# A change to a kernel

A Trainium2 kernel in raw Bass. Each change is traced through the code before it is run; then its result is given, and at the end why.

## The inputs

From the reference program:

~~~python
kernel_name = 'mk_flamingo_gated_d2_seqx_r8_74b1d4'
~~~

The reference program's inputs, by name, type and shape:

~~~text
x: float32 [4, 256, 256]
itok_BxS_13_99985: int32 [4, 256]
ctx_2048: float32 [4, 256, 256]
g_xattn: float32 [2]
g_ffn: float32 [2]
L0_ffn_w_gate: float32 [1024, 256]
L0_ffn_w_up: float32 [1024, 256]
L0_ffn_w_down: float32 [256, 1024]
L1_xattn_Wq: float32 [256, 2048]
L1_xattn_Wk: float32 [256, 2048]
L1_xattn_Wv: float32 [256, 2048]
L1_xattn_Wo: float32 [2048, 256]
L1_ffn_gate_w: float32 [32, 256]
L1_ffn_gate_bias: float32 [32]
L1_ffn_fc1_w: float32 [128, 256]
L1_ffn_fc2_w: float32 [256, 128]
L1_ffn_w1: float32 [32, 128, 128]
L1_ffn_w2: float32 [32, 128, 128]
L1_ffn_shared_up_w: float32 [512, 256]
L1_ffn_shared_down_w: float32 [256, 512]
~~~

## The kernel

This version passes the check below. Parts that the changes do not touch are left out, as marked.

~~~python
import concourse.bass as bass
from concourse import mybir
from contextlib import ExitStack
def flamingo_two_layer_kernel(nc, x, ids, ctx_t, g_xattn, g_ffn, w_gate_t, w_up_t, w_down_t,
                              w_blocks, w_tail, gate_w_t, gate_bias, fc1_t, fc2_t, ident_in, had_in, cw_scratch, k_scratch, v_scratch, out, batches):
    F32, F32R, BF16, I32 = mybir.dt.float32, mybir.dt.float32r, mybir.dt.bfloat16, mybir.dt.int32
    ALU, ACT, AX = mybir.AluOpType, mybir.ActivationFunctionType, mybir.AxisListType
    P = 128
    T, D = x.shape
    NB = batches
    S = T // NB
    NT = T // P
# ... lines 13 to 36 left out
    with ctx:
# ... lines 38 to 41 left out
        xr = sb("xr", [P, NT, D])
# ... lines 43 to 50 left out
        st = sb("st", [P, NT, 6])
# ... lines 52 to 67 left out
        before = sb("before", [P, NGRP, NGRP])
# ... lines 69 to 105 left out
        am2 = sb("am2", [P, 2, 4], F32, region)
# ... lines 107 to 193 left out
        ps = ctx.enter_context(nc.psum_tensor("ps", [P, 8, 512], F32))
# ... lines 195 to 205 left out
        dve_step, pool_step = sem("dve_step"), sem("pool_step")
# ... lines 207 to 222 left out
        had_filled, s2_ready, q2_done, q2_clipped = sem("had_filled"), sem("s2_ready"), sem("q2_done"), sem("q2_clipped")
        q2T_filled, q2T_done, y1_filled, y1_taken = sem("q2T_filled"), sem("q2T_done"), sem("y1_filled"), sem("y1_taken")
        small_split = sem("small_split")
        blk_hi_done, blk_done = sem("blk_hi_done"), sem("blk_done")
        kv_filled, kv_taken = sem("kv_filled"), sem("kv_taken")
        kv_hi_done, kv_split = sem("kv_hi_done"), sem("kv_split")
        k_hi_done, k_done, v_hi_done, v_done = sem("k_hi_done"), sem("k_done"), sem("v_hi_done"), sem("v_done")
        q_filled, q_hi_done, q_done = sem("q_filled"), sem("q_hi_done"), sem("q_done")
        s_filled, max_done, exp_done, rsum_done, probs_done = (
            sem("s_filled"), sem("max_done"), sem("exp_done"), sem("rsum_done"), sem("probs_done"))
        p_filled, p_hi_done, p_done = sem("p_filled"), sem("p_hi_done"), sem("p_done")
        o_filled, o_hi_done, o_done = sem("o_filled"), sem("o_hi_done"), sem("o_done")
        y2_filled, y2_taken = sem("y2_filled"), sem("y2_taken")
        logit_filled, logit_exp = sem("logit_filled"), sem("logit_exp")
        xl_filled, xl_hi_done, xl_done = sem("xl_filled"), sem("xl_hi_done"), sem("xl_done")
        su_filled, su_relu, su_hi_done, su_taken, s_done = (
            sem("su_filled"), sem("su_relu"), sem("su_hi_done"), sem("su_taken"), sem("s_done"))
        sd_added = sem("sd_added")
        ln_counted, ln_ready = sem("ln_counted"), sem("ln_ready")
        sc_done, sbias_done, gtop_done, masked_done, left_done, wsel_done, wden_done = (
            sem("sc_done"), sem("sbias_done"), sem("gtop_done"), sem("masked_done"), sem("left_done"), sem("wsel_done"), sem("wden_done"))
        cw_ready, cwT_filled, cwT_done = sem("cw_ready"), sem("cwT_filled"), sem("cwT_done")
        up_filled, root_done, e_hi_done, e_sq_done, down_done = (
            sem("up_filled"), sem("root_done"), sem("e_hi_done"), sem("e_sq_done"), sem("down_done"))
        low_by_pool, low_by_dve = sem("low_by_pool"), sem("low_by_dve")
        yl_done, y4_filled, y4_taken = sem("yl_done"), sem("y4_filled"), sem("y4_taken")
        block = ctx.enter_context(nc.Block())
        Q_BANK, S_BANK, P_BANK, O_BANK, Y_BANK = [0, 1], [2, 3], [4, 5], 1, [6, 7]
        Y0_PAIR = [6, 0, 2, 6, 0, 2, 6, 0]
        UP_BANK = [2, 3, 4, 5]
        BLOCKS = [("K", 0), ("V", 0), ("Q", 0), ("O", 0), ("K", 1), ("V", 1), ("K", 2), ("Q", 1), ("V", 2), ("O", 1), ("Q", 2),
                  ("K", 3), ("O", 2), ("V", 3), ("Q", 3), ("V", 0), ("O", 3), ("K", 1), ("V", 1), ("K", 2), ("V", 2),
                  ("K", 3), ("V", 3), ("S", 0), ("D", 0)] + [("E", q) for q in range(E // 4)]
        STEP_OF_BLOCK = {0: 10, 1: 11, 2: 12, 3: 13, 4: 14, 5: 15, 6: 16, 7: 17, 9: 18, 11: 19, 13: 20, 15: 21, 17: 22,
                         22: 23, 24: 24, 27: 25, 30: 26, 31: 27}
        UNIT_OF_BLOCK = {0: 28, 6: 29, 9: 30, 12: 31, 16: 32}
        TASK_IN_STEP = {"m6": ("M", 0), "e6": ("M", 1), "e22": ("N", 0), "m23": ("N", 1), "e23": ("L", 0), "m24": ("X", 0),
                        "e24": ("U", 0), "m25": ("U", 1), "e25": ("U", 2), "m26": ("U", 3), "e30": ("C", 0)}
        TASK_IN_UNIT = {6: ("N", 0), 8: ("N", 1), 10: ("L", 0), 11: ("X", 0), 13: ("U", 0), 15: ("U", 1), 17: ("U", 2), 19: ("U", 3),
                        23: ("C", 0)}
        SHARED_DOWN = {3: (0, 0), 4: (0, 1), 5: (0, 2), 9: (0, 3), 61: (1, 0), 62: (1, 1), 63: (1, 2)}
        def result_at(n):
            return (0, slice(0, D)) if n == NT - 1 else (Y_BANK[n % GN // 2], slice(n % 2 * D, (n % 2 + 1) * D))
        def low_on_pool(i):
            return i in (1, 3, 6, 8, 10, 12, 27, 29, 31) if i < E else i % 3 == 1
        def lows(i, on_pool):
            return sum(low_on_pool(k) == on_pool for k in range(i + 1))
        UNITS, SLOT, SLOT_ENDS = [], {}, {}
        for j, (kind, quad) in enumerate(BLOCKS):
            if kind in "KV":
                SLOT[j] = len(SLOT) % 2
                again = (kind, quad) in BLOCKS[:j]
                halves = [0, 1] if (kind, quad) == ("K", 0) else [1] if again else [0]
                UNITS += [(kind, quad, n, g, j) for g in halves for n in range(4)]
                SLOT_ENDS[j] = len(UNITS)
        NF = len(UNITS)
        FILLS = {"a11": 1, "y2": 1, "y6": 4, "u0": 2, "g1": 1, "u1": 3, "f0": 3, "g2": 1, "f1": 2, "d4": 0, "d5": 1, "c6": 1, "d6": 2}
        FRONT_UNITS = sum(FILLS.values())
        slots = [at + str(u) for u in range(NU) for at in "me" if at + str(u) not in TASK_IN_STEP]
        for key in slots[:NF - FRONT_UNITS]:
            FILLS[key] = 1
        FILL_AT = {}
        for key, n in FILLS.items():
            FILL_AT[key] = range(sum(map(len, FILL_AT.values())), sum(map(len, FILL_AT.values())) + n)
        def fills(key):
            return FILL_AT.get(key, ())
        def fill_bank(k):
            if k in FILL_AT["y2"] or k in FILL_AT["y6"]:
                return 4 + k % 2
            if k < FRONT_UNITS:
                return k % 2
            key = slots[k - FRONT_UNITS]
            return 5 if key == "e0" else 1 if key[0] == "m" else 0
        def units_of(u, what):
            g, quad = u // NH, u % NH // 4
            return [k for k, (kind, q, n, half, j) in enumerate(UNITS)
                    if kind == what and q == quad and half == g and (kind == "V" or n == u % 4)]
        def is_raw(u, what):
            return units_of(u, what)[0] < FRONT_UNITS
        def raws(u, what):
# ... lines 303 to 315 stand in the diff
                    if u.lower() + str(i - behind) in FILLS:
                        FFN.append(("W", u.lower() + str(i - behind)))
        FFN += [("C", NT - 1), ("P", 0), ("P", 1), ("D", NT - 1)]
        pair_of, user_before, last_user = {}, {}, {}
        free = [4, 2, 6]
        for u in FFN:
            if u == ("W", "f1"):
                free.insert(0, 0)
            elif u == ("W", "d4"):
                free.remove(0)
            elif u[0] not in "DWP":
                pair_of[u] = free.pop(0)
                free.append(pair_of[u])
                user_before[u] = last_user.get(pair_of[u])
                last_user[pair_of[u]] = u
        def block_parts(j):
            kind, quad = BLOCKS[j]
            if kind == "Q":
                return wq_hi[quad], wq_lo[quad]
            if kind == "O":
                return wo_hi[quad], wo_lo[quad]
            if kind in "KV":
                return kv_w_hi[SLOT[j]], kv_w_lo[SLOT[j]]
            if kind == "S":
                return kv_w_hi[1], kv_w_lo[1]
            if kind == "D":
                return wq_hi[0], wq_lo[0]
            return ((wq_hi[1], wq_lo[1]), (wq_hi[2], wq_lo[2]), (wo_hi[2], wo_lo[2]), (wq_hi[3], wq_lo[3]), (kv_w_hi[0], kv_w_lo[0]),
                    (wo_hi[3], wo_lo[3]), (ex_hi[0], ex_lo[0]), (ex_hi[1], ex_lo[1]))[quad]
        @block.sync
        def _(sp):
            sp.dma_start(xr[:, 0:GN, :], x[0:GT, :].rearrange("(n p) d -> p n d", p=P)).then_inc(ld_x[0], 16)
            def load_context(g):
                s = slice(g * GT, (g + 1) * GT)
                sp.dma_start(cT_raw[:, :, s], ctx_t[:, s].rearrange("(c p) n -> p c n", p=P)).then_inc(ld_ctx[g], 16)
            load_context(0)
            sp.dma_start(eye[:, :], ident_in).then_inc(ld_const, 16)
            load_context(1)
            sp.dma_start(xr[:, GN:NT, :], x[GT:T, :].rearrange("(n p) d -> p n d", p=P)).then_inc(ld_x[1], 16)
            sp.dma_start(ids_row[:, :], ids.rearrange("(a t) -> a t", a=1).broadcast_to([P, T])).then_inc(ld_ids, 16)
            sp.dma_start(ids_col[:, :], ids.rearrange("(n p) -> p n", p=P),
                         allow_slow_non_contiguous=True).then_inc(ld_ids, 16)
            sp.dma_start(gl[:, 0:2], g_xattn.rearrange("(a t) -> a t", a=1).broadcast_to([P, 2])).then_inc(ld_gates, 16)
            sp.dma_start(gl[:, 2:4], g_ffn.rearrange("(a t) -> a t", a=1).broadcast_to([P, 2])).then_inc(ld_gates, 16)
            for i, (w, c) in enumerate(((w_gate_t, DC), (w_up_t, DC), (w_down_t, IC))):
                sp.dma_start(wraw[i][:, :].rearrange("p (c n) -> p c n", c=c),
                             w.rearrange("(c p) n -> p c n", p=P)).then_inc(ld_w[i], 16)
            def load_block(j):
                kind, quad = BLOCKS[j]
                if j >= 2:
                    sp.wait_ge(blk_done, j - 1)
                src = w_blocks["KVQO".index(kind), quad] if kind in "KVQO" else w_tail["SDE".index(kind) + quad]
                sp.dma_start(blk_raw[j % 2][:, :], src).then_inc(ld_blk[j % 2], 16)
            load_block(0)
            load_block(1)
            sp.dma_start(had_raw[:, :, :], had_in).then_inc(ld_had, 16)
            sp.dma_start(fc1_raw[:, :, :], fc1_t.rearrange("(c p) n -> p c n", p=P)).then_inc(ld_small, 16)
            sp.dma_start(gw_raw[:, :, :], gate_w_t.rearrange("(c p) n -> p c n", p=P)).then_inc(ld_small, 16)
            sp.dma_start(fc2[:, :], fc2_t).then_inc(ld_small, 16)
            sp.dma_start(gbias[:, :], gate_bias.rearrange("(a t) -> a t", a=1).broadcast_to([P, E])).then_inc(ld_small, 16)
            def store(key):
                for k in fills(key):
                    kind, quad, n, g, j = UNITS[k]
                    raw = k < FRONT_UNITS
                    sp.wait_ge(kv_taken if raw else kv_split, k + 1 if raw else k + 1 - FRONT_UNITS)
                    for part, src in ((1, kv_out[k % 4]),) if raw else ((0, kv_hi[k % 4]), (1, kv_out[k % 4])):
                        src = src[:, :].bitcast(F32)
                        if kind == "K":
                            dst = k_scratch[g, 4 * quad + n, :, part, :]
                        else:
                            dst = v_scratch[g, 4 * quad:4 * quad + 4, :, part, n, :].rearrange("h p d -> p h d")
                            src = src.rearrange("p (h d) -> p h d", h=4)
                        sp.dma_start(dst, src).then_inc(kv_stored[k % 4], 16)
            def load_head(u, what):
                last = units_of(u, what)[-1]
                for b in range(4):
                    sp.wait_ge(kv_stored[b], 16 * stores_into(b, last))
                if what == "K":
                    hl, src, ld = k_hl[u % 2], k_scratch[u // NH, u % NH], ld_k
                    if u >= 2:
# ... lines 396 to 437 left out
            for u in range(NU):
# ... lines 439 to 446 left out
                if TASK_IN_STEP.get("e" + str(u)) == ("C", 0):
# ... lines 448 to 450 left out
            def store_out(g, n0, n1):
                t0, t1 = g * GN + n0, g * GN + n1
                sp.wait_ge(y4_taken, t1)
                sp.dma_start(out[t0 * P:t1 * P, :].rearrange("(n p) d -> p n d", p=P), xr[:, t0:t1, :]).then_inc(out_stored, 16)
# ... lines 455 to 467 left out
        def _(pool):
            steps = [0]
            def own(ins):
                steps[0] += 1
                ins.then_inc(pool_step, 1)
                pool.wait_ge(pool_step, steps[0])
# ... lines 474 to 493 left out
            for i in range(3):
# ... lines 495 to 497 left out
                own(nc.gpsimd.tensor_scalar(wraw[i][:, :], wraw[i][:, :], wscale[:, i:i + 1], ROUND, ALU.mult, ALU.add))
                own(nc.gpsimd.tensor_scalar(wraw[i][:, :], wraw[i][:, :], ROUND + 1.0, ROUND - 1.0, ALU.min, ALU.max))
                nc.gpsimd.tensor_scalar(wq8[i][:, :], wraw[i][:, :], -ROUND, 1.0, ALU.add, ALU.mult).then_inc(w_ternary, 1)
# ... lines 501 to 513 left out
            for n in range(NT):
# ... lines 515 to 519 left out
                nc.gpsimd.tensor_tensor(fly[:, 0:half], src[:, 0:half], src[:, half:INTER], ALU.add)
# ... lines 521 to 524 left out
                nc.gpsimd.tensor_tensor(d[:, :, 0], f[:, :, 0], f[:, :, 1], ALU.add)
# ... lines 526 to 548 left out
            G = nc.gpsimd
            def newton(v, y, t):
                own(G.tensor_tensor(t, y, y, ALU.mult))
                own(G.tensor_tensor(t, t, v, ALU.mult))
                own(G.tensor_scalar(t, t, 0.5, -1.5, ALU.mult, ALU.add))
                return G.tensor_tensor(y, t, y, ALU.mult)
            def norm_factors(g, n):
# ... lines 556 to 558 left out
                own(G.tensor_scalar(v, mv[:, c, 1], LN_EPS, None, ALU.add))
                own(G.tensor_scalar(y.bitcast(I32), v.bitcast(I32), -0.5, RSQRT_GUESS, ALU.mult, ALU.add))
# ... lines 561 to 563 left out
            def biased(g):
                pool.wait_ge(sc_done, g + 1)
                G.tensor_tensor(sbias[:, :, :], sc[:, :, :], gbias[:, :].unsqueeze(1).to_broadcast([P, GN, E]), ALU.add)\
                    .then_inc(sbias_done, 1)
            def mask_groups(g):
                pool.wait_ge(gtop_done, g + 1)
                own(G.tensor_tensor(gscore[:, :, :].rearrange("p n q -> p (n q)"), gtop[:, :, 0], gtop[:, :, 1], ALU.add))
                other = gscore[:, :, :].unsqueeze(2).to_broadcast([P, GN, NGRP, NGRP])
                own_score = gscore[:, :, :].unsqueeze(3).to_broadcast([P, GN, NGRP, NGRP])
                own(G.tensor_tensor(cmp[:, :, :, :], other, own_score, ALU.subtract))
                own(G.tensor_scalar(eqs[:, :, :, :], cmp[:, :, :, :], 0.0, None, ALU.is_equal))
                G.tensor_scalar(cmp[:, :, :, :], cmp[:, :, :, :], 0.0, None, ALU.is_gt)
                own(G.tensor_tensor(eqs[:, :, :, :], eqs[:, :, :, :],
                                    before[:, :, :].unsqueeze(1).to_broadcast([P, GN, NGRP, NGRP]), ALU.mult))
                own(G.tensor_tensor(cmp[:, :, :, :], cmp[:, :, :, :], eqs[:, :, :, :], ALU.add))
                G.tensor_tensor(grank[:, :, :], cmp[:, :, :, 0], cmp[:, :, :, 1], ALU.add)
                own(G.tensor_tensor(gless[:, :, :], cmp[:, :, :, 2], cmp[:, :, :, 3], ALU.add))
                own(G.tensor_tensor(grank[:, :, :], grank[:, :, :], gless[:, :, :], ALU.add))
                own(G.tensor_scalar(gmask[:, :, :], grank[:, :, :], float(TOPG), None, ALU.is_lt))
                G.tensor_scalar(gless[:, :, :], gmask[:, :, :], 3.0e38, -3.0e38, ALU.mult, ALU.add)
# ... lines 584 to 587 left out
                own(G.tensor_tensor(by_group(masked), by_group(sbias), per_group(gmask), ALU.mult))
                G.tensor_tensor(by_group(masked), by_group(masked), per_group(gless), ALU.add).then_inc(masked_done, 1)
            cw_flat = cw[:, :, :].rearrange("p n e -> p (n e)")
            def choose(g):
                pool.wait_ge(left_done, g + 1)
                own(G.tensor_tensor(sel[:, :, :], masked[:, :, :], left[:, :, :], ALU.subtract))
                own(G.tensor_scalar(sel[:, :, :], sel[:, :, :], 0.0, None, ALU.is_gt))
                G.tensor_tensor(wsel[:, :, :], sel[:, :, :], sc[:, :, :], ALU.mult).then_inc(wsel_done, 1)
            def roots_begin(g):
                pool.wait_ge(wden_done, g + 1)
                own(G.tensor_tensor(cw[:, :, :], wsel[:, :, :], wden[:, :].unsqueeze(2).to_broadcast([P, GN, E]), ALU.mult))
                own(G.tensor_scalar(cwv[:, :], cw_flat, CW_LEAST, None, ALU.max))
                own(G.tensor_scalar(cwy[:, :].bitcast(I32), cwv[:, :].bitcast(I32), -0.5, RSQRT_GUESS, ALU.mult, ALU.add))
            def roots_step():
                own(newton(cwv[:, :], cwy[:, :], cwt[:, :]))
            def roots_end():
                G.tensor_tensor(cw_flat, cw_flat, cwy[:, :], ALU.mult).then_inc(cw_ready, 1)
# ... lines 605 to 668 left out
        def _(act):
# ... lines 670 to 729 left out
            def tokens_back(g):
                act.wait_ge(q1T_filled, g + 1)
                b = pair_of["Q", g]
# ... lines 733 to 745 left out
            for i in range(NT + 3):
                if i < NT:
                    act.wait_ge(gate_filled, i + 1)
                    b = pair_of["G", i]
# ... lines 750 to 757 left out
                if 0 <= i - 3 < NT:
                    act.wait_ge(q2T_filled, i - 2)
                    b = pair_of["C", i - 3]
                    nc.scalar.activation(q2T[:, :, :], ps[:, b:b + 2, :], ACT.Copy, bias=-ROUND).then_inc(q2T_done, 1)
                if 0 <= i - 1 < NT:
                    act.wait_ge(fT_filled, i)
                    b = pair_of["F", i - 1]
# ... lines 765 to 768 left out
                if 0 <= i - 2 < NT:
                    act.wait_ge(s2_ready, i - 1)
                    b = pair_of["H", i - 2]
                    nc.scalar.activation(q2[:, :], ps[:, b:b + 2, :], ACT.Copy,
                                         scale=am2[:, i % 2, 2:3], bias=ROUND).then_inc(q2_done, 1)
# ... lines 774 to 785 left out
                elif i == NT + 1:
                    take("c6")
                    norm_hi(1, 0, pair_of["N", 0])
# ... lines 789 to 827 left out
            def take_task(g, task, bank):
# ... lines 829 to 837 left out
                elif kind == "C":
# ... lines 839 to 895 left out
        def _(dve):
            steps = [0]
            V = nc.vector
            def own(ins):
                steps[0] += 1
                ins.then_inc(dve_step, 1)
                dve.wait_ge(dve_step, steps[0])
            def stats(n):
                return V.bn_stats(st[:, n, :], xr[:, n, :])
            def factors_begin(t0, t1):
# ... lines 906 to 909 left out
                own(V.tensor_scalar(v, mv[:, t0:t1, 1], LN_EPS, None, ALU.add))
                own(V.tensor_scalar(ln_i[:, t0:t1], v.bitcast(I32), 1, None, ALU.logical_shift_right))
                own(V.tensor_scalar(y.bitcast(I32), ln_i[:, t0:t1], -1.0, RSQRT_GUESS, ALU.mult, ALU.add))
# ... lines 913 to 921 left out
            def scaled(g):
                for n in range(g * GN, (g + 1) * GN):
                    last = V.tensor_scalar(h[:, n, :], xr[:, n, :], mv[:, n, 0:1], ln_y[:, n:n + 1], ALU.subtract, ALU.mult)
                return last
            def norm(g, counted=0):
                for n in range(g * GN + counted, (g + 1) * GN):
                    last = stats(n)
# ... lines 929 to 943 left out
            stats(GN)
            stats(GN + 1)
            for c, (hi_done, done) in enumerate(((first_hi_done, first_T_done), (hT_hi_done, hT_done))):
                dve.wait_ge(hi_done, 1)
                V.tensor_tensor(hT_lo[:, c, 0:GT], ps[:, 6 + c, :], hT_hi[:, c, 0:GT].bitcast(F32), ALU.subtract).then_inc(done, 1)
                if c == 0:
                    stats(GN + 2)
# ... lines 951 to 956 left out
            V.tensor_scalar(tgm[:, 0, :], ge_col[:, 0, :], -1.0, 1.0, ALU.mult, ALU.add)
# ... lines 958 to 987 left out
            def add_experts(tiles, counted=None):
                before = {}
                for e in range(NB):
                    for n in tiles:
                        if e == 0:
                            dve.wait_ge(y0_filled, n + 1)
                        else:
                            dve.wait_ge(dve_step, before[n])
                        ins = V.scalar_tensor_tensor(xr[:, n, :], ps[:, Y0_PAIR[n] + e // 2, (e % 2) * D:(e % 2 + 1) * D],
                                                     tgm[:, e, n:n + 1], xr[:, n, :], ALU.mult, ALU.add)
                        if e < NB - 1:
                            steps[0] += 1
                            before[n] = steps[0]
                            ins.then_inc(dve_step, 1)
                        else:
                            ins.then_inc(y0_taken, 1)
                    if e == 0 and counted is not None:
                        dve.wait_ge(y0_taken, counted + 1)
                        stats(counted)
            def quantise(g):
# ... lines 1008 to 1014 left out
                for n in range(GN):
                    last = V.tensor_scalar(qtok[:, n, :], h[:, g * GN + n, :], am_r[:, g * GN + n:g * GN + n + 1], ROUND,
                                           ALU.mult, ALU.add)
# ... lines 1018 to 1038 left out
                dve.wait_ge(exp_done, GB * u + b + 1)
                V.reciprocal(rsum[:, b, :], esum[:, b, :]).then_inc(rsum_done, 1)
            def add_attention(n):
                dve.wait_ge(y2_filled, n // 2 + 1)
                V.scalar_tensor_tensor(xr[:, n, :], ps[:, Y_BANK[n % GN // 2], (n % 2) * D:(n % 2 + 1) * D], tg[:, 1:2],
                                       xr[:, n, :], ALU.mult, ALU.add).then_inc(y2_taken, 1)
            def count(n):
                dve.wait_ge(y2_taken, n + 1)
                return stats(n)
            def aggregate(g):
                for n in range(g * GN, (g + 1) * GN):
                    last = V.bn_aggr(mv[:, n, :], st[:, n, :])
                last.then_inc(ln_counted, 1)
            def normalise(k, tiles):
                dve.wait_ge(ln_ready, k + tiles[0] // GN)
                for n in tiles:
                    last = V.tensor_scalar(h[:, n, :], xr[:, n, :], mv[:, n, 0:1], ln_y[:, n:n + 1], ALU.subtract, ALU.mult)
                return last
            def fill_low(key):
                for k in fills(key):
                    dve.wait_ge(kv_hi_done, k + 1 - FRONT_UNITS)
                    V.tensor_tensor(kv_out[k % 4][:, :], ps[:, fill_bank(k), :], kv_hi[k % 4][:, :].bitcast(F32),
                                    ALU.subtract).then_inc(kv_split, 1)
            def norm_chunk_low(g, c, bank, n):
                dve.wait_ge(hT_hi_done, n)
                s = slice(g * GT, (g + 1) * GT)
                V.tensor_tensor(hT_lo[:, c, s], ps[:, bank, :], hT_hi[:, c, s].bitcast(F32), ALU.subtract).then_inc(hT_done, 1)
            def latent_low(g, bank):
                dve.wait_ge(xl_hi_done, g + 1)
                V.tensor_tensor(xl_lo[g][:, :], ps[:, bank, :], xl_hi[g][:, :].bitcast(F32), ALU.subtract).then_inc(xl_done, 1)
            def shared_relu(n, bank):
                dve.wait_ge(su_filled, n + 1)
                if n >= 2:
                    dve.wait_ge(s_done, n - 1)
                elif n == 0:
                    for b in range(4):
                        dve.wait_ge(kv_stored[b], 16 * stores_into(b, NF - 1))
                V.tensor_scalar(s_sq[:, n % 2, :], ps[:, bank, :], 0.0, None, ALU.max).then_inc(su_relu, 1)
            def scores_of_experts(g):
                dve.wait_ge(logit_exp, g + 1)
                flat = sc[:, :, :].rearrange("p n e -> p (n e)")
                own(V.tensor_scalar(flat, flat, 1.0, None, ALU.add))
                V.reciprocal(flat, flat).then_inc(sc_done, 1)
            def best_of_groups(g, tiles):
                dve.wait_ge(sbias_done, g + 1)
                for n in tiles:
                    for q in range(NGRP):
                        last = V.max(gtop[:, n * NGRP + q, :], sbias[:, n, q * EG:(q + 1) * EG])
                return last
            def best_experts(g):
                dve.wait_ge(masked_done, g + 1)
                for n in range(GN):
                    last = V.max(top8[:, n, :], masked[:, n, :])
                own(last)
                for n in range(GN):
                    last = V.match_replace(left[:, n, :], top8[:, n, :], masked[:, n, :], -3.4e38)
                last.then_inc(left_done, 1)
            def weight_sum(g):
                dve.wait_ge(wsel_done, g + 1)
                own(V.tensor_reduce(wden[:, :], wsel[:, :, :], AX.X, ALU.add))
                own(V.reciprocal(wden[:, :], wden[:, :]))
                V.tensor_scalar(wden[:, :], wden[:, :], ROUTED_SCALE, None, ALU.mult).then_inc(wden_done, 1)
            def step_task_low(key):
                if key not in TASK_IN_STEP:
                    return
                kind, n = TASK_IN_STEP[key]
                bank = 1 if key[0] == "m" else 0
                if kind == "M":
                    norm_chunk_low(1, n, bank, 2 * NG + n)
                elif kind == "N":
                    norm_chunk_low(0, n, bank, 2 * NG + 2 + n)
                elif kind == "X":
                    latent_low(0, bank)
                elif kind == "U":
                    shared_relu(n, bank)
            for n in range(GN):
                add_experts([n], n - 1 if n else None)
            dve.wait_ge(y0_taken, GN)
            own(norm(0, GN - 1))
            quantise(0)
# ... lines 1119 to 1124 stand in the diff
                if i == NT + 2:
                    query_low(0)
                    query_low(1)
                if i < NT:
                    b = pair_of["U", i]
                    dve.wait_ge(silu_done, i + 1)
                    dve.wait_ge(up_values_filled, i + 1)
                    V.tensor_tensor(inner[:, i % 2, :], inner[:, i % 2, :], ps[:, b:b + 2, :].rearrange("p a n -> p (a n)"),
# ... lines 1133 to 1138 stand in the diff
                    dve.wait_ge(had_filled, n + 1)
                    own(V.tensor_reduce(a[:, 0:1], ps[:, b:b + 2, :], AX.XY, ALU.max, apply_absolute_value=True))
                    own(V.tensor_scalar(a[:, 1:2], a[:, 0:1], c_up[:, n:n + 1], Q_EPS, ALU.mult, ALU.max))
                    own(V.reciprocal(a[:, 0:1], a[:, 1:2]))
                    V.tensor_scalar(a[:, 2:3], a[:, 0:1], 128.0, c_up[:, n:n + 1], ALU.mult, ALU.mult).then_inc(s2_ready, 1)
                    V.tensor_scalar(a[:, 3:4], a[:, 1:2], fdown[:, 0:1], None, ALU.mult)
                if i == NT:
                    newton(0, GN, 1)
                if 0 <= i - 1 < NT:
                    n = i - 1
                    b = pair_of["F", n]
# ... lines 1150 to 1168 stand in the diff
                    scaled(0).then_inc(h_ready, 1)
                elif i == NT + 1:
                    norm_lo(1, 0, pair_of["N", 0])
                elif i == NT + 2:
                    own(last)
            for u in range(NU + 1):
                if u < NU:
                    take_max(u, 0)
                if u:
                    fill_low("e" + str(u - 1))
                    step_task_low("e" + str(u - 1))
                if u == NH + 2:
                    add_attention(0)
                    add_attention(1)
                if u:
                    probs_low(u - 1, 0)
                if u < NU:
                    take_max(u, 1)
                fill_low("m" + str(u))
                step_task_low("m" + str(u))
                if u == NH + 2:
                    add_attention(2)
                    add_attention(3)
                if u:
                    probs_low(u - 1, 1)
                if u < NU:
                    invert_sum(u, 0)
                if u + 2 < NU:
                    query_low(u + 2)
                if u < NU:
                    invert_sum(u, 1)
                if u:
                    output_low(u - 1)
                if u == 2:
                    aggregate(1)
                elif u == 4:
                    normalise(0, range(GN, GN + 2))
                elif u == 5:
                    normalise(0, range(GN + 2, NT)).then_inc(h_ready, 1)
                elif u == 18:
                    for n in range(GN):
                        last = count(n)
                    own(last)
                elif u == 19:
                    aggregate(0)
                elif u == 20:
                    normalise(2, range(GN)).then_inc(h_ready, 1)
                elif u == 24:
                    scores_of_experts(0)
                elif u == 25:
                    best_of_groups(0, range(2))
                elif u == 26:
                    best_of_groups(0, range(2, GN)).then_inc(gtop_done, 1)
                elif u == 27:
                    best_experts(0)
                elif u == 28:
                    weight_sum(0)
            def root(i):
                if i >= NI:
                    return
                dve.wait_ge(up_filled, i + 1)
                dve.wait_ge(ld_cw[i % 4], 16 * (i // 4 + 1))
                if i >= 2:
                    dve.wait_ge(e_sq_done, i - 1)
                V.scalar_tensor_tensor(e_r[i % 2][:, :], ps[:, UP_BANK[i % 4], :], 0.0, cw_row[i % 4][:, :],
                                       ALU.max, ALU.mult).then_inc(root_done, 1)
            def expert_low(i):
                if i >= NI or low_on_pool(i):
                    return
                dve.wait_ge(e_sq_done, i + 1)
                if i >= 4:
                    dve.wait_ge(down_done, i - 3)
                V.tensor_tensor(e_lo[i % 4][:, :], ps[:, UP_BANK[i % 4], :], e_hi[i % 4][:, :].bitcast(F32), ALU.subtract)\
                    .then_inc(low_by_dve, 1)
            def add_result(n):
                dve.wait_ge(y4_filled, n // 2 + 1 if n < NT - 1 else NT // 2 + 1)
                bank, s = result_at(n)
                V.scalar_tensor_tensor(xr[:, n, :], ps[:, bank, s], tg[:, 3:4],
                                       xr[:, n, :], ALU.mult, ALU.add).then_inc(y4_taken, 1)
            for i in range(3):
# ... lines 1249 to 1293 left out
        def _(pe):
# ... lines 1295 to 1427 left out
            freed = {"Q": q1T_done, "G": silu_done, "U": inner_done, "C": y1_taken, "H": q2_done, "F": fT_done, "N": hT_done}
# ... lines 1429 to 1433 left out
            def fill(u, n):
# ... lines 1435 to 1440 left out
                if u != "D":
                    b, user = pair_of[u, n], user_before[u, n]
# ... lines 1443 to 1457 left out
                elif u in "GU":
                    pe.wait_ge(q1T_done, n // GN + 1)
                    pe.wait_ge(scales_ready, n // GN + 1)
                    pe.wait_ge(w_ternary, 1 if u == "G" else 2)
                    w = w_gate if u == "G" else w_up
# ... lines 1463 to 1466 left out
                    last.then_inc(gate_filled if u == "G" else up_values_filled, 1)
                elif u == "F":
# ... lines 1469 to 1472 left out
                elif u == "H":
# ... lines 1474 to 1483 left out
                elif u == "C":
# ... lines 1485 to 1488 left out
                else:
                    pe.wait_ge(q2T_done, n + 1)
                    pe.wait_ge(w_ternary, 3)
                    for c in range(IC):
                        last = mm(ps[:, pair_of["C", n], 0:D], q2T[:, c, :], w_down[:, c, :], start=(c == 0), stop=(c == IC - 1))
                    last.then_inc(y1_filled, 1)
# ... lines 1495 to 1548 left out
            def wait_taken(g, task):
# ... lines 1550 to 1558 left out
                elif kind == "U":
# ... lines 1560 to 1562 left out
            def do_task(g, task, bank):
# ... lines 1564 to 1584 left out
                elif kind == "U":
# ... lines 1586 to 1694 left out
def kernel(**inputs):
# ... lines 1696 to 1699 left out
    B, S, D = a["x"].shape
# ... lines 1701 to 1744 left out
~~~

## The check

Each version is built for the chip and then run in the instruction-level simulator with its race detector on. The run must end, and the outputs must be finite and agree with the reference within bounds. A version can fail by a data race, a semaphore race, a deadlock, NaN or inf, wrong values, a read of memory that it has not written, or a refusal by the build. The simulator fills memory that was never written with NaN and refuses most reads of bytes that still belong to an earlier tile.

## Change 1, to the kernel above

~~~diff
--- before.py
+++ after.py
@@ -303,13 +303,13 @@
             return sum(is_raw(v, what) for v in range(u + 1))
         def stores_into(b, k):
             return sum(1 if i < FRONT_UNITS else 2 for i in range(b, k + 1, 4))
-        STAGES = [("G", 0), ("U", 0), ("H", 2), ("C", 3), ("F", 1), ("D", 3)]
+        STAGES = [("G", 0), ("D", 4), ("U", 0), ("H", 2), ("C", 3), ("F", 1), ("D", 3)]
         FFN = [("Q", 0)]
         for i in range(NT + 2):
             if i == GN - 1:
                 FFN.append(("Q", 1))
             for u, behind in STAGES:
-                if 0 <= i - behind < NT:
+                if 0 <= i - behind < NT and (u != "D" or behind == 4 and i <= NT or behind == 3 and i >= NT):
                     FFN.append((u, i - behind))
                     if (u, i) == ("D", NT + 1):
                         FFN.append(("N", 0))
@@ -1119,6 +1119,11 @@
             add_experts([GN])
             add_experts([GN + 1, GN + 2], GN)
             add_experts([GN + 3], GN + 1)
+            def add_tile(n):
+                dve.wait_ge(y1_filled, n + 1)
+                dve.wait_ge(dve_step, steps[0])
+                V.scalar_tensor_tensor(xr[:, n, :], ps[:, pair_of["C", n], 0:D], am2[:, n % 2, 3:4], xr[:, n, :],
+                                       ALU.mult, ALU.add).then_inc(y1_taken, 1)
             dve.wait_ge(y0_taken, NT)
             own(norm(1, 2))
             for i in range(NT + 3):
@@ -1133,6 +1138,8 @@
                                     ALU.mult).then_inc(inner_done, 1)
                 if i == 0:
                     quantise(1)
+                if 4 <= i <= NT:
+                    add_tile(i - 4)
                 if 0 <= i - 2 < NT:
                     n = i - 2
                     b, a = pair_of["H", n], am2[:, n % 2, :]
@@ -1150,19 +1157,16 @@
                     dve.wait_ge(fT_hi_done, n + 1)
                     V.tensor_tensor(fT_lo[:, :, :].rearrange("p c t -> p (c t)"), ps[:, b:b + 2, :].rearrange("p a n -> p (a n)"),
                                     fT_hi[:, :, :].rearrange("p c t -> p (c t)").bitcast(F32), ALU.subtract).then_inc(fT_done, 1)
-                if 0 <= i - 3 < NT:
-                    n = i - 3
-                    dve.wait_ge(y1_filled, n + 1)
-                    dve.wait_ge(dve_step, steps[0])
-                    V.scalar_tensor_tensor(xr[:, n, :], ps[:, pair_of["C", n], 0:D], am2[:, n % 2, 3:4], xr[:, n, :],
-                                           ALU.mult, ALU.add).then_inc(y1_taken, 1)
+                if i >= NT:
+                    add_tile(i - 3)
                 if 0 <= i - 2 < NT:
                     dve.wait_ge(q2_done, i - 1)
                     V.tensor_scalar(q2[:, :], q2[:, :], ROUND + 127.0, ROUND - 128.0, ALU.min, ALU.max).then_inc(q2_clipped, 1)
-                if 0 <= i - 3 < NT:
-                    dve.wait_ge(y1_taken, i - 2)
-                    last = stats(i - 3)
+                for n in [i - 4] * (4 <= i <= NT) + [i - 3] * (i >= NT):
+                    dve.wait_ge(y1_taken, n + 1)
+                    last = stats(n)
                 if i == NT - 1:
+                    own(last)
                     factors_begin(0, GN)
                 elif i == NT:
                     newton(0, GN, 2)
~~~

### Trace

1. Hunks in order.
 - Hunk 1 changes `STAGES` and the guard. ("D", 4) goes between G and U and is used for i <= NT. ("D", 3) stays last and is used for i >= NT. It touches the PE order in `FFN` and the markers d4, d5, d6.
 - Hunk 2 defines `add_tile(n)`, with the former body: `y1_filled`, `dve_step`, `xr`, `ps[pair_of["C", n]]`, `am2[:, n % 2, 3:4]`, `y1_taken`.
 - Hunk 3 calls `add_tile(i - 4)` for 4 <= i <= NT, before the H block.
 - Hunk 4 calls `add_tile(i - 3)` for i >= NT where the block was.
 - Hunk 5 makes the statistics follow the same tiles and puts `own(last)` ahead of `factors_begin(0, GN)` at i = NT - 1.

2. Sizes. `Y0_PAIR` has eight entries, and `add_experts` runs over GN tiles and then GN to GN+3, so GN = 4 and NT = 8.
 Is every D emitted once? Behind 4, i = 4..8 gives D0..D4. Behind 3, i = 8, 9 gives D5, D6. The tail adds D7. All eight appear, in order.
 The test `(u, i) == ("D", NT + 1)` is met once, at i = 9 with D6, so N0 is still appended.

3. Do the fill markers keep their order? FILLS lists f1, d4, d5, c6, d6. At i = 8 there is no G or U, so the order is D4, W d4, H6, C5, F7, D5, W d5. At i = 9 it is H7, C6, W c6, D6, W d6, N0.
 Formerly D4 ended i = 7, directly after F6. Now it opens i = 8, also directly after F6. The marker order is the same, and `free.remove(0)` falls at the same place.

4. Pairs: `elif u[0] not in "DWP"` keeps D out of the rotation, so `pair_of` is unchanged. By hand, from [4,2,6]:
 - Q0=4; G0=2, U0=6; G1=4, U1=2, F0=6; G2=4, U2=2, H0=6, F1=4. After W f1, free = [0,2,6,4].
 - i=3: Q1=0, G3=2, U3=6, H1=4, C0=0, F2=2.
 - i=4: G4=6, D0, U4=4, H2=0, C1=2, F3=6.
 - i=5: G5=4, D1, U5=0, H3=2, C2=6, F4=4.
 - i=6: G6=0, D2, U6=2, H4=6, C3=4, F5=0.
 - i=7: G7=2, D3, U7=6, H5=4, C4=0, F6=2.
 - After d4, free = [6,4,2]: H6=6, C5=4, F7=2, D5, H7=6, C6=4, D6, N0=2, C7=6.

5. Can a unit reuse the pair of C(n) before D(n) has been issued? The freeing semaphore for "C" is `y1_taken`, which needs D(n).
 The reusers are H2 after C0, H3 after C1, H4 after C2, H5 after C3, and C6 after C5. In each case D(n) comes earlier: D0 is before U4 and H2, D3 before U7 and H5, D5 before C6. Pair 0 after C4 goes to the fills behind D5, and D4 is earlier still. PE does not block itself.

6. Does the DVE reach the add that H waits for? At DVE i = 4 the order is the `inner` product of tile 4, `add_tile(0)`, then `had_filled` for tile 2.
 The product needs `silu_done` 5 and `up_values_filled` 5, from G4 and U4. PE issues G4, D0, U4. D0 needs `q2T_done` 1, which ACT gives at i = 3. U4 needs pair 4 from H1, so `q2_done` 2, also from ACT at i = 3. Then `add_tile(0)` raises `y1_taken` to 1 and H2 goes on. ACT at i = 4 takes G4 first and only then waits for C1, which PE issues after H2. No cycle.
 Had the add stayed behind the H block, H2 and the DVE would have waited on each other; its place before `dve.wait_ge(had_filled, n + 1)` prevents that.
 A middle trip, i = 6, is the same with D2, H4 and pair 6. At i = 8 there is no `inner`. `add_tile(4)` needs D4, which waits for `q2T_done` 5, given at ACT i = 7. The late `add_tile(5)` needs D5, after F7, whose DVE part precedes it. At i = 9 and 10 the order is the former one.

7. `q2T` is one buffer. Can ACT overwrite it before D(n) reads it? ACT's copy for tile n+1 waits `q2T_filled` n+2, set by C(n+1). PE issues D(n) before C(n+1): D0 then C1 at i = 4, D4 then C5 at i = 8, and D5 then C6. The PSUM page states that matmuls start and complete in program order, so the reads precede the copy.

8. `am2` has two slots, and the read moved a step later. H of tile n+2, at i = n+4, writes the slot n % 2 that `add_tile(n)` reads. Is the scale replaced first?
 `add_tile(i - 4)` is issued before that H block, and column 3 is written last there, after three `own` waits on instructions behind the add. The VectorE queue is strict FIFO, so the old value is read. At i = 8, tile 4 is read before H6 writes slot 0, while tile 5 uses slot 1, which H7 writes only at i = 9, before `add_tile(6)` on slot 0. At i = 10 tile 7 reads slot 1, and no H follows.

9. Is column 3 complete when read? The write for tile n at i = n+2 carries no increment. The `own` steps of the H block at i = n+3 come behind it, and `dve.wait_ge(dve_step, steps[0])` covers them. For tile 5 at i = 8 the H6 block supplies them, for tile 6 the H7 block. Tile 7's write at i = 9 has no `own` step between it and its add, but `add_tile(6)` stands behind it and raises `y1_taken` to 7, for which the statistics of i = 9 wait; its distance to the add is unchanged by the diff.

10. Statistics. i = 4..7 gives tiles 0..3, i = 8 gives 4 and 5, i = 9 gives 6 and i = 10 gives 7. Each waits `y1_taken` n+1.
 Is tile 3 ready for `factors_begin(0, GN)` at i = 7? Its `bn_stats` is now the immediately preceding instruction, a VectorE read-after-write hazard. `own(last)` attaches `dve_step` to it and waits, which closes this. `scaled(0)` at i = 8 reads `xr` tiles 0..3, all already added. The final `own(last)` covers tile 7, before `aggregate(1)`.

11. Can a `y1_taken` wait be met by a wrong increment? Only the DVE raises it, in tile order 0..7. At i = 8 add 4 and add 5 are both issued before the wait for 5, but the H block's `own` waits separate them. Each D raises `y1_filled` in order as well.

12. Bank conflicts: `add_tile(0)` reads bank 0 while PE runs U4 in pair 4; H2 in pair 0 waits `y1_taken`. `add_tile(3)` reads bank 4, and the pair of U7 is 6. `add_tile(4)` reads bank 0 while H6, C5 and F7 use 6, 4, 2. The fill at d5 takes banks 0 and 1; its wait is in left-out lines, and its position after D4 and the reusable pair are the former ones. Operands of the add are unchanged: one PSUM tensor, the rest SBUF.

13. Weighing: order, pairs, slot life and the statistics hazard all close. The riskiest new access is the later read of `am2[:, n % 2, 3:4]`, closed by the call standing before the H block that rewrites the slot. What remains is the unprinted wait of the fills on pair 0. The forecast is that it passes.

Verdict before the run: it passes the check (chance of passing: 88 in 100).

### Result

The version passed the check. It also gave the right result on a Trainium2 chip.

## Why change 1 passed

A near version failed with a data race:

~~~text
RaceCondition: Single-core race (core 0)
READ(st) without proper synchronization with prior op WRITE(st) which is DVE instruction #243, but this READ is only synchronized with DVE instructions through #239.
Prior Instruction I-3081 : DVE BNStats wait:S[y1_taken]>=4 out=[dt.float32@st_set+18:[[48, 128], [1, 6]]] in=[dt.float32@xr_set+768:[[2048, 128], [1, 256]]] 
Current Instruction I-3085 : DVE BNStatsAggregate out=[dt.float32@mv_set+6:[[16, 128], [1, 2]]] in=[dt.float32@st_set+18:[[48, 128], [1, 6]]]  update:S[dve_step]++1
~~~

From that version to this one:

~~~diff
--- before.py
+++ after.py
@@ -1167,4 +1167,5 @@
                     last = stats(n)
                 if i == NT - 1:
+                    own(last)
                     factors_begin(0, GN)
                 elif i == NT:
~~~

The easiest place to break is the read of tile 3's statistics at `i == NT - 1`. The new loop `for n in [i - 4] * (4 <= i <= NT) + [i - 3] * (i >= NT):` makes `stats(3)` the last DVE instruction before `factors_begin(0, GN)`. In the kernel before the change, `stats(3)` ran one trip earlier, at i = 6, and the `own` waits of the next trip's `had_filled` block came between.

The near version differs only by lacking `own(last)`. Its message names the pair: I-3081, BNStats with `wait:S[y1_taken]>=4`, writes `st_set+18` (tile 3, six values per tile), and I-3085, BNStatsAggregate, reads the same place. The write is DVE instruction #243, while the read is synchronized only through #239. The wait on `y1_taken` belongs to the add before the statistics and says nothing about their completion.

`own(last)` puts a `dve_step` increment on that write and waits for it. The deciding rule comes from the message and from the VectorE page: a read after a write on the same engine is not made safe by queue order or the DRAIN. For chip behaviour, this version was right in its run; no chip run of the near version is shown. The stale reads that the page measured are between consecutive instructions, and one intervening VectorE instruction removed them; here the numbers I-3082 to I-3084 lie between the write and the read.

The trace in hindsight. Step 10 decided it: it named the `bn_stats` directly before the aggregation and closed it with `own(last)`, the very line missing from the near version.

Step 1 is false in "Hunk 5": the diff has four hunks, and the statistics change is inside the fourth.

Step 3 is false in "D6, W d6, N0": the code appends `("N", 0)` before its test for a fill marker, so the order is D6, N0, W d6. The diff does not change that order.

Step 12 is false in "while PE runs U4 in pair 4": the `inner` product ahead of `add_tile(0)` waits for `up_values_filled` 5, so U4 has ended by then. It is also false in "the fill at d5 takes banks 0 and 1": `"d5": 1` is one unit. The earlier entries of `FILLS` sum to 18, so it is k = 18, and `k % 2` gives bank 0 only; k = 19 at c6 takes bank 1.

Step 12 for the fill's wait rested on left-out lines. The pass shows no race there in the simulator run.

To carry over. When a change delays a VectorE write until no waited step stands between it and its VectorE reader, check that the write itself, or a later VectorE instruction ahead of the reader, carries an increment which the reader's side waits for, or that an explicit drain stands between them. A wait on the write's own input does not cover it.
